# A change to a kernel

A Trainium2 kernel in raw Bass. Each change is traced through the code before it is run; then its result is given, and at the end why.

## The inputs

From the reference program:

~~~python
kernel_name = 'mk_adj_resnorm_d4_adj_r2_c570d3'
~~~

The reference program's inputs, by name, type and shape:

~~~text
x: float32 [128, 128, 256]
adj: float32 [128, 128, 128]
L0_gnn_W1: float32 [256, 256]
L0_gnn_b1: float32 [256]
L0_gnn_W2: float32 [256, 256]
L0_gnn_b2: float32 [256]
L0_gnn_W3: float32 [256, 256]
L0_gnn_b3: float32 [256]
L1_gnn_W1: float32 [512, 256]
L1_gnn_b1: float32 [512]
L1_gnn_gamma: float32 [512]
L1_gnn_beta: float32 [512]
L1_gnn_W2: float32 [256, 512]
L1_gnn_b2: float32 [256]
L2_gnn_W_qk: float32 [128, 256]
L2_gnn_W_v: float32 [256, 256]
L3_gnn_Wv: float32 [256, 256]
L3_gnn_bv: float32 [256]
L3_gnn_aw: float32 [512, 1]
L3_gnn_ab: float32 [1]
L3_gnn_Wk: float32 [3, 256, 256]
L3_gnn_bk: float32 [3, 256]
~~~

## The kernel

This version passes the check below. Parts that the changes do not touch are left out, as marked.

~~~python
from contextlib import ExitStack
import concourse.bass as bass
from concourse import mybir
ALU = mybir.AluOpType
ACT = mybir.ActivationFunctionType
AX = mybir.AxisListType
F32 = mybir.dt.float32
F32R = mybir.dt.float32r
P = 128
EPS = 1e-5
TINY = 1.1754944e-38
class Signal:
    def __init__(self, sem, per_pair):
        self.sem, self.per = sem, per_pair
    def at(self, pair, k=None):
        return pair * self.per + (self.per if k is None else k)
# ... lines 17 to 23 left out
):
    B, N, F = x.shape
    G = 2
    PAIRS = B // G
    FC = F // P
    DH = hyp_w1.shape[0]
    HC = DH // P
    QK = att_wqk.shape[0]
    DA = QK // 2
    QKV = QK + F
# ... lines 34 to 41 left out
    with ExitStack() as ctx:
        def sb(name, shape, dtype=F32):
            return ctx.enter_context(nc.sbuf_tensor(name, shape, dtype))
        def halves(name, shape):
            return sb(name + "_hi", shape, F32R), sb(name + "_lo", shape, F32R)
        def sem(name):
            return ctx.enter_context(nc.semaphore(name))
        def signal(name, per_pair=1):
            return Signal(sem(name), per_pair)
        ident = sb("ident", [P, P])
# ... lines 52 to 59 stand in the diff
        hyp_w1_nat = sb("hyp_w1_nat", [P, HC, F])
        hyp_w1T = halves("hyp_w1T", [P, FC, DH])
        hyp_b1_rows = sb("hyp_b1_rows", [P, DH])
        gamma_col = sb("gamma_col", [P, HC])
        beta_col = sb("beta_col", [P, HC])
        hyp_w2_nat = sb("hyp_w2_nat", [P, FC, DH])
        hyp_w2T = sb("hyp_w2T", [P, HC, F])
        hyp_w2g_raw = sb("hyp_w2g_raw", [P, HC, F])
        hyp_w2g = halves("hyp_w2g", [P, HC, F])
# ... lines 69 to 72 left out
        w_qkv = halves("w_qkv", [P, FC, QKV])
# ... lines 74 to 82 left out
        w_hop01 = halves("w_hop01", [P, FC, 2 * F])
        w_s_hop2 = halves("w_s_hop2", [P, FC, 2 + F])
# ... lines 85 to 87 left out
        x_in = sb("x_in", [P, G, F])
        adj_in = sb("adj_in", [P, G, N])
# ... lines 90 to 98 stand in the diff
        incT = sb("incT", [P, G, N])
        incT_w = sb("incT_w", [P, G, N + 2])
# ... lines 101 to 110 left out
        deg_inv = sb("deg_inv", [P, G])
        row_sum = sb("row_sum", [P, G])
        kxT = halves("kxT", [P, FC, G, N])
        h_pre = sb("h_pre", [P, G, DH])
        h_act = sb("h_act", [P, G, DH])
        z = sb("z", [P, G, DH])
        kzT = halves("kzT", [P, G, HC, N])
        xx = sb("xx", [P, G, F])
        r1_base = sb("r1_base", [P, G, F])
        r1 = sb("r1", [P, G, F])
        x2 = sb("x2", [P, G, F])
        adjT2 = sb("adjT2", [P, G, N])
        x2T = halves("x2T", [P, FC, G, N])
        qkv = sb("qkv", [P, G, QKV])
# ... lines 125 to 132 left out
        r2 = sb("r2", [P, G, F])
        x3 = sb("x3", [P, G, F])
        adjT3 = sb("adjT3", [P, G, N])
        x3T = halves("x3T", [P, FC, G, N])
# ... lines 137 to 145 left out
        y01 = sb("y01", [P, G, 2 * F])
# ... lines 147 to 150 left out
        r3 = sb("r3", [P, G, F])
        y_out = sb("y_out", [P, G, F])
        NORMS = ("ln0", "lnh", "ln1", "ln2", "ln3")
        stats = {n: sb(n + "_stats", [P, G, 6]) for n in NORMS}
# ... lines 155 to 161 left out
        bank = [[ctx.enter_context(nc.psum_tensor(f"layer{l}_{b}", [P, 512], F32)) for b in range(2)]
# ... lines 163 to 167 left out
        x_loaded, adj_loaded, y_stored = signal("x_loaded", 16), signal("adj_loaded", 16), signal("y_stored", 16)
        adjT_ps, ax_ps, h1_ps, s2_ps, as2_ps, s3_ps, gcn_ps = (
            signal(n) for n in ("adjT_ps", "ax_ps", "h1_ps", "s2_ps", "as2_ps", "s3_ps", "gcn_ps"))
        k_ps, kx_ps, hyp2_ps = (signal(n) for n in ("k_ps", "kx_ps", "hyp2_ps"))
        hyp1_ps, kz_ps = signal("hyp1_ps", 2), signal("kz_ps", 2)
        x2T_ps, ak_ps, score_ps, prob_ps = (signal(n) for n in ("x2T_ps", "ak_ps", "score_ps", "prob_ps"))
# ... lines 174 to 179 stand in the diff
        h1_sb, h2_sb, kz_hi, qkv_sb, s_y2_sb, y01_sb, relu_sb = (
            signal(n, 2) for n in ("h1_sb", "h2_sb", "kz_hi", "qkv_sb", "s_y2_sb", "y01_sb", "relu_sb"))
        edge_exp, prob_exp = signal("edge_exp", 4), signal("prob_exp")
        ax_lo, kx_lo, x2T_lo, x3T_lo, kz_lo = (
            signal("ax_lo"), signal("kx_lo"), signal("x2T_lo"), signal("x3T_lo"), signal("kz_lo", 2))
        inc_made = signal("inc_made", 2)
        size_floor, size_inv, deg_rhs_set = signal("size_floor"), signal("size_inv"), signal("deg_rhs_set", 2)
        incw_made = signal("incw_made", 2)
        deg_prep, deg_recip, deg_done = signal("deg_prep", 2), signal("deg_recip"), signal("deg_done", 2)
        hyp1_pre = signal("hyp1_pre", 2)
# ... lines 190 to 192 left out
        s_sb, s02_sb, e_maxed, y0_sb, rsum_eps, rsum_inv, hop1_sb, hop2_sb = (
            signal("s_sb"), signal("s02_sb"), signal("e_maxed"), signal("y0_sb"),
            signal("rsum_eps", 2), signal("rsum_inv"), signal("hop1_sb", 2), signal("hop2_sb", 2))
        summed = {n: signal(n + "_summed", 1 if n in ("ln0", "ln3") else 2) for n in NORMS if n != "lnh"}
        stated = {n: signal(n + "_stated", 2) for n in NORMS}
# ... lines 198 to 200 left out
        normed = {n: signal(n + "_normed", 2) for n in NORMS}
# ... lines 202 to 204 left out
        alpha_made = signal("alpha_made", 2)
        adj1_kept, adj2_kept, adj3_kept, x3_copied = (
            signal(n, 16) for n in ("adj1_kept", "adj2_kept", "adj3_kept", "x3_copied"))
        def later(pair):
            return not (isinstance(pair, int) and pair == 0)
# ... lines 210 to 214 left out
            for t in range(PAIRS, PAIRS + STAGES - 1):
                step(t, range(t - PAIRS + 1, STAGES))
# ... lines 217 to 223 stand in the diff
        for k in range(HOPS):
            const(w_hop_raw[:, :, k, :], dif_wk[k].rearrange("(c p) n -> p c n", p=P))
# ... lines 226 to 229 left out
        const(hyp_b1_rows[:], hyp_b1.partition_broadcast(P))
        const(ab_col[:], dif_ab.partition_broadcast(P))
        for dst, src, n in ((b1_col, gcn_b1, FC), (b2_col, gcn_b2, FC), (gamma_col, hyp_gamma, HC),
                            (beta_col, hyp_beta, HC), (bv_col, dif_bv, FC)):
# ... lines 234 to 243 left out
        def _(sp):
            for dst, src in const_dmas:
                sp.dma_start(dst, src).then_inc(consts_in, 16)
            def load(t):
                if later(t):
                    sp.wait_ge(adjT_ps.sem, adjT_ps.at(t - 1))
                sp.dma_start(adj_in[:], adj_pairs[t]).then_inc(adj_loaded.sem, 16)
                if later(t):
                    sp.wait_ge(ax_ps.sem, ax_ps.at(t - 1))
                    sp.wait_ge(x_b3_made.sem, x_b3_made.at(t - 1))
                sp.dma_start(x_in[:], x_pairs[t]).then_inc(x_loaded.sem, 16)
# ... lines 255 to 262 stand in the diff
                    load(p0 + 1)
                if 4 in on:
                    sp.wait_ge(normed["ln3"].sem, normed["ln3"].at(p4))
# ... lines 266 to 284 stand in the diff
                step(t, range(t + 1))
            with sp.Fori(STAGES, PAIRS - 1) as t:
# ... lines 287 to 289 left out
            sp.wait_ge(y_stored.sem, y_stored.at(PAIRS - 1))
        @block.tensor
        def _(pe):
            mm, turn = nc.tensor.matmul, nc.tensor.transpose
# ... lines 294 to 307 left out
            for o in range(FC):
                for c in range(FC):
                    last = turn(everything[6][:, o * F + c * P:o * F + (c + 1) * P],
# ... lines 311 to 320 left out
            for o in range(FC):
                last = mm(everything[7][:, F + 8:F + 10], bv_col[:, o:o + 1].to_broadcast([P, P]), aw_cols[:, :, o],
# ... lines 323 to 326 left out
            def turn_x(dst, src):
                for c in range(FC):
                    for g in range(G):
                        at = (c * G + g) * N
                        last = turn(dst[:, at:at + N], src[:, g, c * P:(c + 1) * P], ident[:])
                return last
            def nodes_mix(dst, src, mix):
                for c in range(FC):
                    for g in range(G):
                        at = (c * G + g) * N
                        last = mm(dst[:, at:at + N], src[:, g, c * P:(c + 1) * P], mix[:, g, :], start=True, stop=True)
                return last
            def mm3(dst, lhsT, rhs, start, stop):
                mm(dst, lhsT[0], rhs[0], start=start, stop=False)
                mm(dst, lhsT[0], rhs[1], start=False, stop=False)
                return mm(dst, lhsT[1], rhs[0], start=False, stop=stop)
            def part(pair, *at):
                return pair[0][at], pair[1][at]
            ALL = slice(None)
# ... lines 346 to 353 stand in the diff
                for h in range(HC):
# ... lines 355 to 360 stand in the diff
                    pe.wait_ge(incw_made.sem, incw_made.at(p1))
                    pe.wait_ge(deg_rhs_set.sem, deg_rhs_set.at(p1))
                    if later(p1):
                        pe.wait_ge(kz_lo.sem, kz_lo.at(p1 - 1, 1))
                    for g in range(G):
                        last = mm(bank[1][1][:, g * (N + 2):(g + 1) * (N + 2)], incT[:, g, :], incT_w[:, g, :],
                                  start=True, stop=True)
                    last.then_inc(k_ps.sem, 1)
                if 0 in on:
                    pe.wait_ge(adj_loaded.sem, adj_loaded.at(p0))
                    if later(p0):
                        pe.wait_ge(summed["ln0"].sem, summed["ln0"].at(p0 - 1))
                    for g in range(G):
                        last = turn(bank[0][0][:, g * N:(g + 1) * N], adj_in[:, g, :], ident[:])
                    last.then_inc(adjT_ps.sem, 1)
                if 3 in on:
                    pe.wait_ge(normed["ln2"].sem, normed["ln2"].at(p3))
# ... lines 378 to 380 left out
                if 1 in on:
                    pe.wait_ge(k_sb.sem, k_sb.at(p1))
                    pe.wait_ge(normed["ln0"].sem, normed["ln0"].at(p1))
                    if later(p1):
                        pe.wait_ge(summed["ln1"].sem, summed["ln1"].at(p1 - 1))
                    nodes_mix(bank[1][0], x1, kmat).then_inc(kx_ps.sem, 1)
                if 0 in on:
                    pe.wait_ge(adjT_sb.sem, adjT_sb.at(p0))
                    pe.wait_ge(x_loaded.sem, x_loaded.at(p0))
                    if later(p0):
                        pe.wait_ge(s3_sb.sem, s3_sb.at(p0 - 1))
# ... lines 392 to 411 stand in the diff
                        pe.wait_ge(prob_sb.sem, prob_sb.at(p2 - 1))
                    turn_x(bank[2][0], x2).then_inc(x2T_ps.sem, 1)
                if 0 in on:
                    pe.wait_ge(ax_lo.sem, ax_lo.at(p0))
                    for h in range(FC):
                        for c in range(FC):
                            last = mm3(bank[0][0][:, h * G * N:(h + 1) * G * N], part(w1, ALL, c, slice(h * P, (h + 1) * P)),
                                       part(axT, ALL, c, ALL, ALL), start=(c == 0), stop=(c == FC - 1))
                    last.then_inc(h1_ps.sem, 1)
                if 3 in on:
                    pe.wait_ge(s_y2_sb.sem, s_y2_sb.at(p3))
                    for g in range(G):
# ... lines 424 to 445 stand in the diff
                    pe.wait_ge(adj2_kept.sem, adj2_kept.at(p2))
                    for g in range(G):
                        last = mm(bank[2][1][:, g * DA:(g + 1) * DA], adjT2[:, g, :], qkv[:, g, DA:2 * DA],
                                  start=True, stop=True)
                    last.then_inc(ak_ps.sem, 1)
# ... lines 451 to 455 left out
                if 2 in on:
                    pe.wait_ge(scored.sem, scored.at(p2))
                    mm(bank[2][0][0:G, 0:N], score[:], ident[:], start=True, stop=True).then_inc(score_ps.sem, 1)
# ... lines 459 to 469 stand in the diff
                if 2 in on:
                    pe.wait_ge(prob_normed.sem, prob_normed.at(p2))
                    mm(bank[2][0][:, 0:G], prob_row[:], ident[0:G, 0:G], start=True, stop=True).then_inc(prob_ps.sem, 1)
                if 0 in on:
                    pe.wait_ge(s3_sb.sem, s3_sb.at(p0))
                    for g in range(G):
                        last = mm(bank[0][0][:, g * F:(g + 1) * F], adjT0[:, g, :], s3[:, g, :], start=True, stop=True)
# ... lines 477 to 487 stand in the diff
                        last = mm(bank[3][1][:, g * F:(g + 1) * F], alphaT[:, g, :], hop1[:, g, :],
                                  start=True, stop=True)
                    last.then_inc(hop2_ps.sem, 1)
            all_steps(pe, step)
        @block.scalar
        def _(act):
            def copy(dst, src):
                return nc.scalar.activation(dst, src, ACT.Copy)
            def flat(a):
                return a[:].rearrange("p a b c -> p (a b c)") if len(a.shape) == 4 else a[:].rearrange("p a b -> p (a b)")
            def normalise(n, p, dst, src):
                act.wait_ge(shifted[n].sem, shifted[n].at(p))
# ... lines 500 to 505 stand in the diff
            def step(t, on):
                p0, p1, p2, p3, p4 = t, t - 1, t - 2, t - 3, t - 4
                if 1 in on:
                    act.wait_ge(k_ps.sem, k_ps.at(p1))
                    if later(p1):
                        act.wait_ge(deg_done.sem, deg_done.at(p1 - 1))
                    copy(flat(kdeg), bank[1][1][:, 0:G * (N + 2)]).then_inc(k_sb.sem, 1)
# ... lines 513 to 520 left out
                if 1 in on:
                    act.wait_ge(kx_ps.sem, kx_ps.at(p1))
                    copy(flat(kxT[0]), bank[1][0][:]).then_inc(kx_hi.sem, 1)
                if 2 in on:
                    normalise("ln1", p2, x2, r1)
                if 0 in on:
                    act.wait_ge(ax_ps.sem, ax_ps.at(p0))
                    copy(flat(axT[0]), bank[0][1][:]).then_inc(ax_hi.sem, 1)
                if 3 in on:
                    for g in range(G):
# ... lines 531 to 549 stand in the diff
                    if later(p3):
                        act.wait_ge(e_maxed.sem, e_maxed.at(p3 - 1))
                    for g in range(G):
                        row = bank[3][0][:, g * N:(g + 1) * N]
                        nc.scalar.activation(e_pos[:, g, :], row, ACT.Exp,
                                             bias=s_col[:, g:g + 1]).then_inc(edge_exp.sem, 1)
                        nc.scalar.activation(e_neg[:, g, :], row, ACT.Exp, scale=0.2,
                                             bias=s_col02[:, g:g + 1]).then_inc(edge_exp.sem, 1)
                if 4 in on:
                    if later(p4):
# ... lines 560 to 576 stand in the diff
                if 1 in on:
                    keep_mixed(0, p1)
# ... lines 579 to 586 stand in the diff
                    act.wait_ge(max_found.sem, max_found.at(p2))
                    if later(p2):
                        act.wait_ge(prob_normed.sem, prob_normed.at(p2 - 1))
                    nc.scalar.activation(prob_e[:], bank[2][0][0:G, 0:N], ACT.Exp, bias=neg_max[:],
                                         accum_out=prob_sum[:]).then_inc(prob_exp.sem, 1)
                if 0 in on:
# ... lines 593 to 600 stand in the diff
            act.wait_ge(consts_in, CONSTS)
            all_steps(act, step)
        @block.vector
        def _(dve):
            v = nc.vector
            everything = bank[0] + bank[1] + bank[2] + bank[3]
            def split(pair, src):
                v.tensor_copy(pair[0], src).then_inc(split_hi, 1)
                splits[0] += 1
                dve.wait_ge(split_hi, splits[0])
                v.tensor_tensor(pair[1], src, pair[0].bitcast(F32), ALU.subtract).then_inc(split_lo, 1)
# ... lines 612 to 614 left out
            def whole(pair):
                form = "p a b -> p (a b)" if len(pair[0].shape) == 3 else "p a b c -> p (a b c)"
                return pair[0][:].rearrange(form), pair[1][:].rearrange(form)
# ... lines 618 to 622 left out
            for c in range(FC):
                split(rows(hyp_w1T, c), everything[c][:])
# ... lines 625 to 631 stand in the diff
            dve.wait_ge(weights_kept, 3)
            for h in range(HC):
                v.tensor_scalar(hyp_w2g_raw[:, h, :], hyp_w2T[:, h, :], gamma_col[:, h:h + 1], None,
                                ALU.mult).then_inc(gamma_in, 1)
            v.tensor_tensor(bk_tmp[:], bk_rows[:, 0, :], bk_rows[:, 1, :], ALU.add).then_inc(bias_summed, 1)
            dve.wait_ge(gamma_in, HC)
            split(whole(hyp_w2g), hyp_w2g_raw[:].rearrange("p a b -> p (a b)"))
# ... lines 639 to 647 left out
            v.tensor_tensor(s_const[:], s_part[:, 0:1], s_part[:, 1:2], ALU.add).then_inc(setup_done, 1)
            dve.wait_ge(setup_done, 6)
            v.tensor_tensor(s_const[:], s_const[:], ab_col[:], ALU.add).then_inc(setup_done, 1)
            dve.wait_ge(setup_done, SETUP)
            dve.wait_ge(split_lo, splits[0])
            dve.wait_ge(consts_set, 2)
            def trailing(done, dst, src, hi):
# ... lines 655 to 667 stand in the diff
                v.scalar_tensor_tensor(square_sum[n][:], half_sum[:, :, 0], EPS * size, half_sum[:, :, 1],
                                       ALU.add, ALU.add).then_inc(gap_taken[n].sem, 1)
                dve.wait_ge(gap_taken[n].sem, gap_taken[n].at(p, 1))
                v.scalar_tensor_tensor(neg_mean[n][:], mean_gap[n][:], 0.5, half_mean[:, :, 0],
                                       ALU.mult, ALU.subtract).then_inc(gap_used[n].sem, 1)
                v.scalar_tensor_tensor(gap_square[n][:], mean_gap[n][:], 0.25, mean_gap[n][:],
                                       ALU.mult, ALU.mult).then_inc(gap_used[n].sem, 1)
                dve.wait_ge(gap_used[n].sem, gap_used[n].at(p))
                v.scalar_tensor_tensor(var_eps[n][:], square_sum[n][:], 1.0 / size, gap_square[n][:],
                                       ALU.mult, ALU.add).then_inc(averaged[n].sem, 1)
# ... lines 678 to 682 left out
            def step(t, on):
                p0, p1, p2, p3, p4 = t, t - 1, t - 2, t - 3, t - 4
# ... lines 685 to 687 left out
                if 1 in on:
# ... lines 689 to 692 left out
                    v.reciprocal(deg_rec[:], deg_safe[:]).then_inc(deg_recip.sem, 1)
                    dve.wait_ge(deg_recip.sem, deg_recip.at(p1))
# ... lines 695 to 700 stand in the diff
                    dve.wait_ge(ax_hi.sem, ax_hi.at(p0))
                    trailing(ax_lo, flat(axT[1]), bank[0][1][:], flat(axT[0]))
                if 3 in on:
                    dve.wait_ge(s_y2_sb.sem, s_y2_sb.at(p3))
                    v.tensor_scalar(s_col[:], s_y2[:, :, 0], s_const[:], None, ALU.add).then_inc(s_sb.sem, 1)
# ... lines 706 to 727 stand in the diff
                        dve.wait_ge(alpha_made.sem, alpha_made.at(p3 - 1))
# ... lines 729 to 734 stand in the diff
                                               ALU.mult, ALU.add).then_inc(r1_based.sem, 1)
                if 0 in on:
                    dve.wait_ge(adjT_sb.sem, adjT_sb.at(p0))
# ... lines 738 to 743 stand in the diff
                    v.reciprocal(edge_inv[:], edge_size1[:]).then_inc(size_inv.sem, 1)
# ... lines 745 to 750 stand in the diff
                if 2 in on:
                    dve.wait_ge(ak_ps.sem, ak_ps.at(p2))
                    for g in range(G):
                        v.scalar_tensor_tensor(qak[:, g, :], bank[2][1][:, g * DA:(g + 1) * DA], INV_SCALE,
                                               qkv[:, g, 0:DA], ALU.mult, ALU.mult,
# ... lines 756 to 767 left out
                if 2 in on:
                    dve.wait_ge(prob_exp.sem, prob_exp.at(p2))
                    v.reciprocal(prob_inv[:], prob_sum[:]).then_inc(sum_inverted.sem, 1)
                    dve.wait_ge(sum_inverted.sem, sum_inverted.at(p2))
                    v.tensor_scalar(prob_row[:], prob_e[:], prob_inv[:], None, ALU.mult).then_inc(prob_normed.sem, 1)
                if 3 in on:
                    for g in range(G):
                        dve.wait_ge(hop1_ps.sem, hop1_ps.at(p3, g + 1))
                        v.tensor_scalar(sum_eps[:, g:g + 1], bank[3][g][:, F:F + 1], 1e-12, None,
# ... lines 777 to 782 stand in the diff
                                               y01[:, g, F:2 * F], ALU.mult, ALU.add).then_inc(hop1_sb.sem, 1)
# ... lines 784 to 806 stand in the diff
                    for g in range(G):
                        v.scalar_tensor_tensor(hop2[:, g, :], bank[3][1][:, g * F:(g + 1) * F], sum_inv[:, g:g + 1],
                                               y0[:, g, :], ALU.mult, ALU.add).then_inc(hop2_sb.sem, 1)
            all_steps(dve, step)
        @block.gpsimd
        def _(pool):
            gp = nc.gpsimd
            gp.memset(ident[:], 0.0).then_inc(ident_zero, 1)
            pool.wait_ge(ident_zero, 1)
            gp.affine_select(out=ident[:], in_=ident[:], compare_op=ALU.not_equal, fill=1.0, base=0,
                             pattern=[[-1, P]], channel_multiplier=1).then_inc(ident_made, 1)
            gp.memset(s_y2[:, :, 2 + F:], 1.0).then_inc(consts_set, 1)
            gp.memset(neg_half[:], -0.5).then_inc(consts_set, 1)
            pool.wait_ge(consts_set, 2)
# ... lines 821 to 826 stand in the diff
                    pool.wait_ge(normed[n].sem, normed[n].at(p - 1))
                gp.tensor_tensor(rstd[n][:], var_eps[n][:], neg_half[:], ALU.pow).then_inc(rooted[n].sem, 1)
                if n != "lnh":
                    pool.wait_ge(rooted[n].sem, rooted[n].at(p))
                    gp.tensor_tensor(shift[n][:], neg_mean[n][:], rstd[n][:], ALU.mult).then_inc(shifted[n].sem, 1)
            def step(t, on):
                p0, p1, p2, p3, p4 = t, t - 1, t - 2, t - 3, t - 4
                if 2 in on:
                    root("ln1", p2)
                if 1 in on:
                    pool.wait_ge(normed["ln0"].sem, normed["ln0"].at(p1))
                    if later(p1):
                        pool.wait_ge(r1_based.sem, r1_based.at(p1 - 1))
                    gp.tensor_tensor(flat(xx), flat(x1), flat(hyp_b2_rows), ALU.add).then_inc(xx_half.sem, 1)
                    pool.wait_ge(xx_half.sem, xx_half.at(p1))
                    gp.tensor_tensor(flat(xx), flat(xx), flat(x1), ALU.add).then_inc(xx_made.sem, 1)
                if 0 in on:
                    pool.wait_ge(x_loaded.sem, x_loaded.at(p0))
# ... lines 845 to 850 stand in the diff
                    root("ln3", p4)
                if 3 in on:
                    pool.wait_ge(e_maxed.sem, e_maxed.at(p3))
                    pool.wait_ge(adj3_kept.sem, adj3_kept.at(p3))
                    if later(p3):
                        pool.wait_ge(hop2_ps.sem, hop2_ps.at(p3 - 1))
# ... lines 857 to 862 stand in the diff
                    gp.tensor_tensor(y0[:], y01[:, :, 0:F], bk_sum[:], ALU.add).then_inc(y0_sb.sem, 1)
                if 2 in on:
                    root("ln2", p2)
                if 0 in on:
                    root("ln0", p0)
# ... lines 868 to 886 left out
~~~

## The check

Each version is built for the chip and then run in the instruction-level simulator with its race detector on. The run must end, and the outputs must be finite and agree with the reference within bounds. A version can fail by a data race, a semaphore race, a deadlock, NaN or inf, wrong values, a read of memory that it has not written, or a refusal by the build. The simulator fills memory that was never written with NaN and refuses most reads of bytes that still belong to an earlier tile.

## Change 1, to the kernel above

~~~diff
--- before.py
+++ after.py
@@ -52,8 +52,10 @@
         neg_half = sb("neg_half", [P, G])
         w1_raw = sb("w1_raw", [P, FC, F])
         w1 = halves("w1", [P, FC, F])
-        w2 = sb("w2", [P, FC, F])
-        w3 = sb("w3", [P, FC, F])
+        w2_raw = sb("w2_raw", [P, FC, F])
+        w2 = halves("w2", [P, FC, F])
+        w3_raw = sb("w3_raw", [P, FC, F])
+        w3 = halves("w3", [P, FC, F])
         b1_col = sb("b1_col", [P, FC])
         b2_col = sb("b2_col", [P, FC])
         b3_rows = sb("b3_rows", [P, G, F])
@@ -90,9 +92,11 @@
         adjT0 = sb("adjT0", [P, G, N])
         x_b3 = sb("x_b3", [P, G, F])
         axT = halves("axT", [P, FC, G, N])
-        h1T = sb("h1T", [P, FC, G, N])
+        h1T_raw = sb("h1T_raw", [P, FC, G, N])
+        h1T = halves("h1T", [P, FC, G, N])
         s2 = sb("s2", [P, G, F])
-        h2T = sb("h2T", [P, FC, G, N])
+        h2T_raw = sb("h2T_raw", [P, FC, G, N])
+        h2T = halves("h2T", [P, FC, G, N])
         s3 = sb("s3", [P, G, F])
         r0 = sb("r0", [P, G, F])
         x1 = sb("x1", [P, G, F])
@@ -174,6 +178,7 @@
         qkv_ps = signal("qkv_ps", 2)
         x3T_ps, s_row_ps, hop2_ps = (signal(n) for n in ("x3T_ps", "s_row_ps", "hop2_ps"))
         s_y2_ps, y01_ps, hop1_ps = signal("s_y2_ps", 2), signal("y01_ps", 2), signal("hop1_ps", 2)
+        h1_hi, h1_lo, h2_hi, h2_lo = (signal(n) for n in ("h1_hi", "h1_lo", "h2_hi", "h2_lo"))
         adjT_sb, ax_hi, s2_sb, s3_sb, k_sb, kx_hi, x2T_hi, x3T_hi = (
             signal(n) for n in (
                 "adjT_sb", "ax_hi", "s2_sb", "s3_sb", "k_sb", "kx_hi", "x2T_hi", "x3T_hi"))
@@ -217,7 +222,7 @@
         const_dmas = []
         def const(dst, src):
             const_dmas.append((dst, src))
-        for dst, src in ((w1_raw, gcn_w1), (w2, gcn_w2), (w3, gcn_w3), (hyp_w1_nat, hyp_w1), (hyp_w2_nat, hyp_w2),
+        for dst, src in ((w1_raw, gcn_w1), (w2_raw, gcn_w2), (w3_raw, gcn_w3), (hyp_w1_nat, hyp_w1), (hyp_w2_nat, hyp_w2),
                          (wv_nat, att_wv), (dif_wv_nat, dif_wv)):
             const(dst[:], src.rearrange("(c p) n -> p c n", p=P))
         const(wqk_nat[:], att_wqk)
@@ -255,8 +260,8 @@
             def step(t, on):
                 p0, p1, p2, p3, p4 = t, t - 1, t - 2, t - 3, t - 4
                 if 3 in on:
-                    if 4 in on:
-                        sp.wait_ge(summed["ln3"].sem, summed["ln3"].at(p4))
+                    if later(p3):
+                        sp.wait_ge(summed["ln3"].sem, summed["ln3"].at(p3 - 1))
                     sp.wait_ge(normed["ln2"].sem, normed["ln2"].at(p3))
                     sp.dma_start(x3_kept[:], x3[:]).then_inc(x3_copied.sem, 16)
                 if 0 in on and not (isinstance(p0, int) and p0 == PAIRS - 1):
@@ -266,19 +271,19 @@
                     sp.dma_start(out_pairs[p4], y_out[:]).then_inc(y_stored.sem, 16)
                 if 2 in on:
                     sp.wait_ge(ak_ps.sem, ak_ps.at(p2))
-                    if 3 in on:
-                        sp.wait_ge(alpha_made.sem, alpha_made.at(p3))
+                    if later(p2):
+                        sp.wait_ge(alpha_made.sem, alpha_made.at(p2 - 1))
                     sp.dma_start(adjT3[:], adjT2[:]).then_inc(adj3_kept.sem, 16)
                 if 1 in on:
-                    if 2 in on:
-                        sp.wait_ge(adj3_kept.sem, adj3_kept.at(p2))
+                    if later(p1):
+                        sp.wait_ge(adj3_kept.sem, adj3_kept.at(p1 - 1))
                     sp.wait_ge(adj1_kept.sem, adj1_kept.at(p1))
                     sp.dma_start(adjT2[:], adjT1[:]).then_inc(adj2_kept.sem, 16)
                 if 0 in on:
                     sp.wait_ge(gcn_ps.sem, gcn_ps.at(p0))
                     sp.wait_ge(deg_rhs_set.sem, deg_rhs_set.at(p0))
-                    if 1 in on:
-                        sp.wait_ge(adj2_kept.sem, adj2_kept.at(p1))
+                    if later(p0):
+                        sp.wait_ge(adj2_kept.sem, adj2_kept.at(p0 - 1))
                     sp.dma_start(adjT1[:], adjT0[:]).then_inc(adj1_kept.sem, 16)
             load(0)
             for t in range(STAGES):
@@ -346,8 +351,8 @@
             def weigh(dst, srcT, w):
                 for g in range(G):
                     for c in range(FC):
-                        last = mm(dst[:, g * F:(g + 1) * F], srcT[:, c, g, :], w[:, c, :],
-                                  start=(c == 0), stop=(c == FC - 1))
+                        last = mm3(dst[:, g * F:(g + 1) * F], part(srcT, ALL, c, g, ALL), part(w, ALL, c, ALL),
+                                   start=(c == 0), stop=(c == FC - 1))
                 return last
             def graph_mix(g, p):
                 pe.wait_ge(normed["lnh"].sem, normed["lnh"].at(p, g + 1))
@@ -355,6 +360,31 @@
                     last = mm(bank[1][1 - g][:, h * N:(h + 1) * N], z[:, g, h * P:(h + 1) * P], kmat[:, g, :],
                               start=True, stop=True)
                 last.then_inc(kz_ps.sem, 1)
+            def hyper_widen(g):
+                for c in range(FC):
+                    last = mm3(bank[1][1 - g][:, 0:DH], part(kxT, ALL, c, g, ALL), part(hyp_w1T, ALL, c, ALL),
+                               start=(c == 0), stop=(c == FC - 1))
+                return last
+            def hyper_narrow(g):
+                for h in range(HC):
+                    last = mm3(bank[1][0][:, g * F:(g + 1) * F], part(kzT, ALL, g, h, ALL), part(hyp_w2g, ALL, h, ALL),
+                               start=(h == 0), stop=(h == HC - 1))
+                return last
+            def attend(g):
+                for c in range(FC):
+                    last = mm3(bank[2][1 - g][:, 0:QKV], part(x2T, ALL, c, g, ALL), part(w_qkv, ALL, c, ALL),
+                               start=(c == 0), stop=(c == FC - 1))
+                return last
+            def score_and_last_hop(g):
+                for c in range(FC):
+                    last = mm3(bank[3][g][:, 0:2 + F], part(x3T, ALL, c, g, ALL), part(w_s_hop2, ALL, c, ALL),
+                               start=(c == 0), stop=(c == FC - 1))
+                return last
+            def first_hops(g):
+                for c in range(FC):
+                    last = mm3(bank[3][1 - g][:], part(x3T, ALL, c, g, ALL), part(w_hop01, ALL, c, ALL),
+                               start=(c == 0), stop=(c == FC - 1))
+                return last
             def step(t, on):
                 p0, p1, p2, p3, p4 = t, t - 1, t - 2, t - 3, t - 4
                 if 1 in on:
@@ -392,20 +422,16 @@
                     nodes_mix(bank[0][1], x_in, adjT0).then_inc(ax_ps.sem, 1)
                 if 3 in on:
                     pe.wait_ge(x3T_lo.sem, x3T_lo.at(p3))
+                    score_and_last_hop(0).then_inc(s_y2_ps.sem, 1)
+                if 3 in on:
                     if later(p3):
                         pe.wait_ge(hop2_sb.sem, hop2_sb.at(p3 - 1))
-                    for g in range(G):
-                        for c in range(FC):
-                            last = mm3(bank[3][g][:, 0:2 + F], part(x3T, ALL, c, g, ALL), part(w_s_hop2, ALL, c, ALL),
-                                       start=(c == 0), stop=(c == FC - 1))
-                        last.then_inc(s_y2_ps.sem, 1)
+                    score_and_last_hop(1).then_inc(s_y2_ps.sem, 1)
                 if 1 in on:
                     pe.wait_ge(kx_lo.sem, kx_lo.at(p1))
-                    for g in range(G):
-                        for c in range(FC):
-                            last = mm3(bank[1][1 - g][:, 0:DH], part(kxT, ALL, c, g, ALL), part(hyp_w1T, ALL, c, ALL),
-                                       start=(c == 0), stop=(c == FC - 1))
-                        last.then_inc(hyp1_ps.sem, 1)
+                    hyper_widen(0).then_inc(hyp1_ps.sem, 1)
+                if 1 in on:
+                    hyper_widen(1).then_inc(hyp1_ps.sem, 1)
                 if 2 in on:
                     pe.wait_ge(normed["ln1"].sem, normed["ln1"].at(p2))
                     if later(p2):
@@ -424,22 +450,17 @@
                         last = turn(bank[3][0][:, g * N:(g + 1) * N], s_y2[:, g, 1:2].to_broadcast([P, P]), ident[:])
                     last.then_inc(s_row_ps.sem, 1)
                 if 3 in on:
-                    for g in range(G):
-                        if g == 1:
-                            pe.wait_ge(edge_exp.sem, edge_exp.at(p3))
-                        for c in range(FC):
-                            last = mm3(bank[3][1 - g][:], part(x3T, ALL, c, g, ALL), part(w_hop01, ALL, c, ALL),
-                                       start=(c == 0), stop=(c == FC - 1))
-                        last.then_inc(y01_ps.sem, 1)
+                    first_hops(0).then_inc(y01_ps.sem, 1)
+                if 3 in on:
+                    pe.wait_ge(edge_exp.sem, edge_exp.at(p3))
+                    first_hops(1).then_inc(y01_ps.sem, 1)
                 if 2 in on:
                     pe.wait_ge(x2T_lo.sem, x2T_lo.at(p2))
-                    for g in range(G):
-                        for c in range(FC):
-                            last = mm3(bank[2][1 - g][:, 0:QKV], part(x2T, ALL, c, g, ALL), part(w_qkv, ALL, c, ALL),
-                                       start=(c == 0), stop=(c == FC - 1))
-                        last.then_inc(qkv_ps.sem, 1)
-                if 0 in on:
-                    pe.wait_ge(h1_sb.sem, h1_sb.at(p0))
+                    attend(0).then_inc(qkv_ps.sem, 1)
+                if 2 in on:
+                    attend(1).then_inc(qkv_ps.sem, 1)
+                if 0 in on:
+                    pe.wait_ge(h1_lo.sem, h1_lo.at(p0))
                     weigh(bank[0][1], h1T, w2).then_inc(s2_ps.sem, 1)
                 if 2 in on:
                     pe.wait_ge(qkv_sb.sem, qkv_sb.at(p2))
@@ -459,11 +480,11 @@
                 if 1 in on:
                     graph_mix(1, p1)
                 if 0 in on:
-                    pe.wait_ge(h2_sb.sem, h2_sb.at(p0))
+                    pe.wait_ge(h2_lo.sem, h2_lo.at(p0))
                     weigh(bank[0][1], h2T, w3).then_inc(s3_ps.sem, 1)
                 if 3 in on:
-                    pe.wait_ge(y01_sb.sem, y01_sb.at(p3))
-                    for g in range(G):
+                    for g in range(G):
+                        pe.wait_ge(y01_sb.sem, y01_sb.at(p3, 2 - g))
                         pe.wait_ge(alpha_made.sem, alpha_made.at(p3, g + 1))
                         mm(bank[3][g][:, 0:F + 1], alphaT[:, g, :], s_y2[:, g, 2:2 + F + 1],
                            start=True, stop=True).then_inc(hop1_ps.sem, 1)
@@ -477,11 +498,9 @@
                     last.then_inc(gcn_ps.sem, 1)
                 if 1 in on:
                     pe.wait_ge(kz_lo.sem, kz_lo.at(p1))
-                    for g in range(G):
-                        for h in range(HC):
-                            last = mm3(bank[1][0][:, g * F:(g + 1) * F], part(kzT, ALL, g, h, ALL), part(hyp_w2g, ALL, h, ALL),
-                                       start=(h == 0), stop=(h == HC - 1))
-                    last.then_inc(hyp2_ps.sem, 1)
+                    hyper_narrow(0)
+                if 1 in on:
+                    hyper_narrow(1).then_inc(hyp2_ps.sem, 1)
                 if 3 in on:
                     pe.wait_ge(hop1_sb.sem, hop1_sb.at(p3))
                     for g in range(G):
@@ -500,6 +519,17 @@
                 for g in range(G):
                     nc.scalar.activation(dst[:, g, :], src[:, g, :], ACT.Identity, bias=shift[n][:, g:g + 1],
                                          scale=rstd[n][:, g:g + 1]).then_inc(normed[n].sem, 1)
+            def rectify(g, p):
+                act.wait_ge(hyp1_pre.sem, hyp1_pre.at(p, g + 1))
+                if later(p):
+                    act.wait_ge(normed["lnh"].sem, normed["lnh"].at(p - 1, g + 1))
+                nc.scalar.activation(h_act[:, g, :], h_pre[:, g, :], ACT.Relu).then_inc(relu_sb.sem, 1)
+            def keep_hops(g, p):
+                act.wait_ge(y01_ps.sem, y01_ps.at(p, g + 1))
+                copy(y01[:, g, :], bank[3][1 - g][:]).then_inc(y01_sb.sem, 1)
+            def keep_qkv(g, p):
+                act.wait_ge(qkv_ps.sem, qkv_ps.at(p, g + 1))
+                copy(qkv[:, g, :], bank[2][1 - g][:, 0:QKV]).then_inc(qkv_sb.sem, 1)
             def keep_mixed(g, p):
                 act.wait_ge(kz_ps.sem, kz_ps.at(p, g + 1))
                 copy(kzT[0][:, g, :, :].rearrange("p h n -> p (h n)"), bank[1][1 - g][:]).then_inc(kz_hi.sem, 1)
@@ -531,19 +561,20 @@
                         act.wait_ge(s_y2_ps.sem, s_y2_ps.at(p3, g + 1))
                         copy(s_y2[:, g, 0:2 + F], bank[3][g][:, 0:2 + F]).then_inc(s_y2_sb.sem, 1)
                 if 1 in on:
-                    for g in range(G):
-                        act.wait_ge(hyp1_pre.sem, hyp1_pre.at(p1, g + 1))
-                        if later(p1):
-                            act.wait_ge(normed["lnh"].sem, normed["lnh"].at(p1 - 1, g + 1))
-                        nc.scalar.activation(h_act[:, g, :], h_pre[:, g, :], ACT.Relu).then_inc(relu_sb.sem, 1)
+                    rectify(0, p1)
+                if 1 in on:
+                    rectify(1, p1)
                 if 2 in on:
                     act.wait_ge(x2T_ps.sem, x2T_ps.at(p2))
                     copy(flat(x2T[0]), bank[2][0][:]).then_inc(x2T_hi.sem, 1)
                 if 0 in on:
                     act.wait_ge(h1_ps.sem, h1_ps.at(p0))
                     for c in range(FC):
-                        nc.scalar.activation(h1T[:, c, :, :], bank[0][0][:, c * G * N:(c + 1) * G * N], ACT.Relu,
+                        nc.scalar.activation(h1T_raw[:, c, :, :], bank[0][0][:, c * G * N:(c + 1) * G * N], ACT.Relu,
                                              bias=b1_col[:, c:c + 1]).then_inc(h1_sb.sem, 1)
+                if 0 in on:
+                    act.wait_ge(h1_sb.sem, h1_sb.at(p0))
+                    copy(flat(h1T[0]), flat(h1T_raw)).then_inc(h1_hi.sem, 1)
                 if 3 in on:
                     act.wait_ge(s_row_ps.sem, s_row_ps.at(p3))
                     act.wait_ge(s02_sb.sem, s02_sb.at(p3))
@@ -560,17 +591,17 @@
                         act.wait_ge(y_stored.sem, y_stored.at(p4 - 1))
                     normalise("ln3", p4, y_out, r3)
                 if 3 in on:
-                    for g in range(G):
-                        act.wait_ge(y01_ps.sem, y01_ps.at(p3, g + 1))
-                        if later(p3):
-                            act.wait_ge(y0_sb.sem, y0_sb.at(p3 - 1))
-                        copy(y01[:, g, :], bank[3][1 - g][:]).then_inc(y01_sb.sem, 1)
-                if 2 in on:
-                    for g in range(G):
-                        act.wait_ge(qkv_ps.sem, qkv_ps.at(p2, g + 1))
-                        if later(p2):
-                            act.wait_ge(summed["ln2"].sem, summed["ln2"].at(p2 - 1))
-                        copy(qkv[:, g, :], bank[2][1 - g][:, 0:QKV]).then_inc(qkv_sb.sem, 1)
+                    if later(p3):
+                        act.wait_ge(y0_sb.sem, y0_sb.at(p3 - 1))
+                    keep_hops(0, p3)
+                if 3 in on:
+                    keep_hops(1, p3)
+                if 2 in on:
+                    if later(p2):
+                        act.wait_ge(summed["ln2"].sem, summed["ln2"].at(p2 - 1))
+                    keep_qkv(0, p2)
+                if 2 in on:
+                    keep_qkv(1, p2)
                 if 0 in on:
                     act.wait_ge(s2_ps.sem, s2_ps.at(p0))
                     copy(flat(s2), bank[0][1][:]).then_inc(s2_sb.sem, 1)
@@ -579,8 +610,11 @@
                 if 0 in on:
                     act.wait_ge(as2_ps.sem, as2_ps.at(p0))
                     for c in range(FC):
-                        nc.scalar.activation(h2T[:, c, :, :], bank[0][0][:, c * G * N:(c + 1) * G * N], ACT.Relu,
+                        nc.scalar.activation(h2T_raw[:, c, :, :], bank[0][0][:, c * G * N:(c + 1) * G * N], ACT.Relu,
                                              bias=b2_col[:, c:c + 1]).then_inc(h2_sb.sem, 1)
+                if 0 in on:
+                    act.wait_ge(h2_sb.sem, h2_sb.at(p0))
+                    copy(flat(h2T[0]), flat(h2T_raw)).then_inc(h2_hi.sem, 1)
                 if 1 in on:
                     keep_mixed(1, p1)
                 if 2 in on:
@@ -593,8 +627,8 @@
                     act.wait_ge(s3_ps.sem, s3_ps.at(p0))
                     copy(flat(s3), bank[0][1][:]).then_inc(s3_sb.sem, 1)
                 if 2 in on:
-                    if 3 in on:
-                        act.wait_ge(x3_copied.sem, x3_copied.at(p3))
+                    if later(p2):
+                        act.wait_ge(x3_copied.sem, x3_copied.at(p2 - 1))
                     normalise("ln2", p2, x3, r2)
                 if 0 in on:
                     normalise("ln0", p0, x1, r0)
@@ -625,7 +659,8 @@
             for c in range(FC):
                 split(rows(w_qkv, c), everything[4 + c][:, 0:QKV])
             dve.wait_ge(consts_in, CONSTS)
-            split(whole(w1), w1_raw[:].rearrange("p a b -> p (a b)"))
+            for pair, raw in ((w1, w1_raw), (w2, w2_raw), (w3, w3_raw)):
+                split(whole(pair), raw[:].rearrange("p a b -> p (a b)"))
             for c in range(FC):
                 split(rows(w_hop01, c), w_hop_raw[:, c, 0:2, :].rearrange("p k n -> p (k n)"))
             split((w_s_hop2[0][:, :, 2:2 + F], w_s_hop2[1][:, :, 2:2 + F]), w_hop_raw[:, :, 2, :])
@@ -655,13 +690,16 @@
                 v.tensor_tensor(dst, src, hi.bitcast(F32), ALU.subtract).then_inc(done.sem, 1)
             def flat(a):
                 return a[:].rearrange("p a b c -> p (a b c)") if len(a.shape) == 4 else a[:].rearrange("p a b -> p (a b)")
-            def statistics(n, p, src, ready):
-                for g in range(G):
-                    ready(g)
-                    v.bn_stats(stats[n][:, g, :], src[:, g, :]).then_inc(stated[n].sem, 1)
+            def widened(g, p):
+                dve.wait_ge(hyp1_ps.sem, hyp1_ps.at(p, g + 1))
+                dve.wait_ge(deg_done.sem, deg_done.at(p))
+                v.scalar_tensor_tensor(h_pre[:, g, :], bank[1][1 - g][:, 0:DH], deg_inv[:, g:g + 1],
+                                       hyp_b1_rows[:], ALU.mult, ALU.add).then_inc(hyp1_pre.sem, 1)
+            def measure(n, g, src):
+                v.bn_stats(stats[n][:, g, :], src[:, g, :]).then_inc(stated[n].sem, 1)
+            def average(n, p, size):
                 half_mean = stats[n][:, :, 1::3]
                 half_sum = stats[n][:, :, 2::3]
-                size = src.shape[2]
                 dve.wait_ge(stated[n].sem, stated[n].at(p))
                 v.tensor_tensor(mean_gap[n][:], half_mean[:, :, 0], half_mean[:, :, 1], ALU.subtract)\
                     .then_inc(gap_taken[n].sem, 1)
@@ -695,6 +733,7 @@
                     v.tensor_tensor(deg_inv[:], deg_rec[:], deg_pos[:], ALU.mult).then_inc(deg_done.sem, 1)
                     dve.wait_ge(deg_done.sem, deg_done.at(p1, 1))
                     v.tensor_tensor(row_sum[:], deg_inv[:], deg[:, :, 0], ALU.mult).then_inc(deg_done.sem, 1)
+                if 1 in on:
                     dve.wait_ge(kx_hi.sem, kx_hi.at(p1))
                     trailing(kx_lo, flat(kxT[1]), bank[1][0][:], flat(kxT[0]))
                 if 0 in on:
@@ -706,22 +745,29 @@
                     dve.wait_ge(s_sb.sem, s_sb.at(p3))
                     v.tensor_scalar(s_col02[:], s_col[:], 0.2, None, ALU.mult).then_inc(s02_sb.sem, 1)
                 if 1 in on:
-                    for g in range(G):
-                        dve.wait_ge(hyp1_ps.sem, hyp1_ps.at(p1, g + 1))
-                        dve.wait_ge(deg_done.sem, deg_done.at(p1))
-                        v.scalar_tensor_tensor(h_pre[:, g, :], bank[1][1 - g][:, 0:DH], deg_inv[:, g:g + 1],
-                                               hyp_b1_rows[:], ALU.mult, ALU.add).then_inc(hyp1_pre.sem, 1)
+                    widened(0, p1)
+                if 1 in on:
+                    widened(1, p1)
                 if 2 in on:
                     dve.wait_ge(x2T_hi.sem, x2T_hi.at(p2))
                     trailing(x2T_lo, flat(x2T[1]), bank[2][0][:], flat(x2T[0]))
                 if 1 in on:
-                    statistics("lnh", p1, h_act, lambda g: dve.wait_ge(relu_sb.sem, relu_sb.at(p1, g + 1)))
+                    for g in range(G):
+                        dve.wait_ge(relu_sb.sem, relu_sb.at(p1, g + 1))
+                        measure("lnh", g, h_act)
+                if 1 in on:
+                    average("lnh", p1, DH)
                 if 4 in on:
                     dve.wait_ge(hop2_sb.sem, hop2_sb.at(p4))
                     dve.wait_ge(x3_copied.sem, x3_copied.at(p4))
                     v.scalar_tensor_tensor(flat(r3), flat(hop2), 0.0, flat(x3_kept), ALU.max, ALU.add)\
                         .then_inc(summed["ln3"].sem, 1)
-                    statistics("ln3", p4, r3, lambda g: dve.wait_ge(summed["ln3"].sem, summed["ln3"].at(p4)))
+                if 4 in on:
+                    dve.wait_ge(summed["ln3"].sem, summed["ln3"].at(p4))
+                    for g in range(G):
+                        measure("ln3", g, r3)
+                if 4 in on:
+                    average("ln3", p4, F)
                 if 3 in on:
                     dve.wait_ge(edge_exp.sem, edge_exp.at(p3))
                     if later(p3):
@@ -729,6 +775,7 @@
                     v.tensor_tensor(flat(e_max), flat(e_pos), flat(e_neg), ALU.max).then_inc(e_maxed.sem, 1)
                 if 1 in on:
                     normalise("lnh", p1, z, h_act)
+                if 1 in on:
                     dve.wait_ge(xx_made.sem, xx_made.at(p1))
                     for g in range(G):
                         v.scalar_tensor_tensor(r1_base[:, g, :], hyp_shift[:], row_sum[:, g:g + 1], xx[:, g, :],
@@ -738,6 +785,7 @@
                     for g in range(G):
                         v.tensor_scalar(incT[:, g, :], adjT0[:, g, :], 0.0, None, ALU.not_equal, ALU.add,
                                         accum_out=edge_size[:, g:g + 1]).then_inc(inc_made.sem, 1)
+                if 0 in on:
                     dve.wait_ge(inc_made.sem, inc_made.at(p0))
                     v.tensor_scalar(edge_size1[:], edge_size[:], 1.0, None, ALU.max).then_inc(size_floor.sem, 1)
                     dve.wait_ge(size_floor.sem, size_floor.at(p0))
@@ -745,6 +793,8 @@
                     dve.wait_ge(size_inv.sem, size_inv.at(p0))
                     v.tensor_tensor(incT_w[:, :, N], edge_inv[:], edge_size[:], ALU.mult).then_inc(deg_rhs_set.sem, 1)
                     v.tensor_copy(incT_w[:, :, N + 1], adjT0[:, :, 0]).then_inc(deg_rhs_set.sem, 1)
+                if 0 in on:
+                    dve.wait_ge(size_inv.sem, size_inv.at(p0))
                     for g in range(G):
                         v.tensor_scalar(incT_w[:, g, 0:N], incT[:, g, :], edge_inv[:, g:g + 1], None,
                                         ALU.mult).then_inc(incw_made.sem, 1)
@@ -777,6 +827,7 @@
                                         ALU.add).then_inc(rsum_eps.sem, 1)
                     dve.wait_ge(rsum_eps.sem, rsum_eps.at(p3))
                     v.reciprocal(sum_inv[:], sum_eps[:]).then_inc(rsum_inv.sem, 1)
+                if 3 in on:
                     dve.wait_ge(rsum_inv.sem, rsum_inv.at(p3))
                     for g in range(G):
                         v.scalar_tensor_tensor(hop1[:, g, :], bank[3][g][:, 0:F], sum_inv[:, g:g + 1],
@@ -784,23 +835,39 @@
                 if 2 in on:
                     dve.wait_ge(prob_ps.sem, prob_ps.at(p2))
                     v.tensor_copy(prob[:], bank[2][0][:, 0:G]).then_inc(prob_sb.sem, 1)
+                if 2 in on:
                     dve.wait_ge(prob_sb.sem, prob_sb.at(p2))
                     for g in range(G):
                         v.scalar_tensor_tensor(r2[:, g, :], qkv[:, g, QK:QKV], prob[:, g:g + 1], x2[:, g, :],
                                                ALU.mult, ALU.add).then_inc(summed["ln2"].sem, 1)
-                    statistics("ln2", p2, r2, lambda g: dve.wait_ge(summed["ln2"].sem, summed["ln2"].at(p2, g + 1)))
+                if 2 in on:
+                    for g in range(G):
+                        dve.wait_ge(summed["ln2"].sem, summed["ln2"].at(p2, g + 1))
+                        measure("ln2", g, r2)
+                if 2 in on:
+                    average("ln2", p2, F)
                 if 0 in on:
                     dve.wait_ge(gcn_ps.sem, gcn_ps.at(p0))
                     dve.wait_ge(x_b3_made.sem, x_b3_made.at(p0))
                     v.tensor_tensor(flat(r0), bank[0][0][:], flat(x_b3), ALU.add).then_inc(summed["ln0"].sem, 1)
-                    statistics("ln0", p0, r0, lambda g: dve.wait_ge(summed["ln0"].sem, summed["ln0"].at(p0)))
+                if 0 in on:
+                    dve.wait_ge(summed["ln0"].sem, summed["ln0"].at(p0))
+                    for g in range(G):
+                        measure("ln0", g, r0)
+                if 0 in on:
+                    average("ln0", p0, F)
                 if 1 in on:
                     dve.wait_ge(hyp2_ps.sem, hyp2_ps.at(p1))
                     dve.wait_ge(r1_based.sem, r1_based.at(p1))
                     for g in range(G):
                         v.scalar_tensor_tensor(r1[:, g, :], bank[1][0][:, g * F:(g + 1) * F], deg_inv[:, g:g + 1],
                                                r1_base[:, g, :], ALU.mult, ALU.add).then_inc(summed["ln1"].sem, 1)
-                    statistics("ln1", p1, r1, lambda g: dve.wait_ge(summed["ln1"].sem, summed["ln1"].at(p1, g + 1)))
+                if 1 in on:
+                    for g in range(G):
+                        dve.wait_ge(summed["ln1"].sem, summed["ln1"].at(p1, g + 1))
+                        measure("ln1", g, r1)
+                if 1 in on:
+                    average("ln1", p1, F)
                 if 3 in on:
                     dve.wait_ge(hop2_ps.sem, hop2_ps.at(p3))
                     dve.wait_ge(y0_sb.sem, y0_sb.at(p3))
@@ -821,6 +888,11 @@
             pool.wait_ge(consts_in, CONSTS)
             def flat(a):
                 return a[:].rearrange("p a b -> p (a b)")
+            def trailing(done, pair, src):
+                def whole(a):
+                    return a[:].rearrange("p a b c -> p (a b c)")
+                gp.tensor_tensor(whole(pair[1]), whole(src), whole(pair[0]).bitcast(F32), ALU.subtract)\
+                    .then_inc(done.sem, 1)
             def root(n, p):
                 pool.wait_ge(averaged[n].sem, averaged[n].at(p))
                 if later(p):
@@ -845,6 +917,12 @@
                     if later(p0):
                         pool.wait_ge(summed["ln0"].sem, summed["ln0"].at(p0 - 1))
                     gp.tensor_tensor(flat(x_b3), flat(x_in), flat(b3_rows), ALU.add).then_inc(x_b3_made.sem, 1)
+                if 0 in on:
+                    pool.wait_ge(h1_hi.sem, h1_hi.at(p0))
+                    trailing(h1_lo, h1T, h1T_raw)
+                if 0 in on:
+                    pool.wait_ge(h2_hi.sem, h2_hi.at(p0))
+                    trailing(h2_lo, h2T, h2T_raw)
                 if 1 in on:
                     root("lnh", p1)
                 if 4 in on:
@@ -857,6 +935,7 @@
                     for g in range(G):
                         gp.tensor_tensor(alphaT[:, g, :], e_max[:, g, :], adjT3[:, g, :],
                                          ALU.mult).then_inc(alpha_made.sem, 1)
+                if 3 in on:
                     pool.wait_ge(y01_sb.sem, y01_sb.at(p3))
                     if later(p3):
                         pool.wait_ge(hop2_sb.sem, hop2_sb.at(p3 - 1))
~~~

### Trace

Step 1. The diff, in order.
- SBUF: `w2`, `w3`, `h1T`, `h2T` become F32R hi/lo pairs, with new `w2_raw`, `w3_raw`, `h1T_raw`, `h2T_raw`.
- Signals `h1_hi`, `h1_lo`, `h2_hi`, `h2_lo`, one per pair.
- Const DMAs land in `w2_raw`, `w3_raw`.
- SP: `if k in on` guards become `later(...)`, with `p4` written as `p3 - 1` and so on.
- PE: `weigh` uses `mm3`; helpers `hyper_widen`, `hyper_narrow`, `attend`, `score_and_last_hop`, `first_hops`; `weigh` waits become `h1_lo`, `h2_lo`; `hop2_sb` moves to g = 1 of bank[3]; `y01_sb` is waited per g.
- ACT: helpers `rectify`, `keep_hops`, `keep_qkv`; Relu writes the raw buffers, followed by new copies to `h1T[0]`, `h2T[0]`; the `x3_copied` wait is rewritten.
- DVE: splits for `w2`, `w3`; `statistics` becomes `measure` and `average`; blocks are cut in two.
- Pool: new `trailing`; two new blocks between `x_b3` and `root("lnh", p1)`.

Step 2. Space and operands. `bank[0][1]` holds FC*G*N = 512 columns; `flat(axT[0])` matches it. With G = 2 and N = P = 128, FC = 2 and F = 256. Each `[P, FC, F]` or `[P, FC, G, N]` fp32 buffer is 2 KiB per partition. Four buffers become three each, so growth is 8 × 2 KiB = 16 KiB. Several allocations are left out, so the total cannot be formed. Pool's `trailing` reads and writes only SBUF (`h1T_raw`, `h1T`), so the Trainium skill's PSUM page, which bars GpSimd from PSUM, is respected.

Step 3. Are the new weight halves written before PE reads them? `for pair, raw in ((w1, w1_raw), (w2, w2_raw), (w3, w3_raw))` follows `dve.wait_ge(consts_in, CONSTS)`, and `dve.wait_ge(split_lo, splits[0])` counts all splits. PE's startup wait is left out, but `weigh` at t = 0 waits `h1_lo`, which follows `ax_lo`, sent by DVE only after that setup. That closes it.

Step 4. SP guards. At t = 3, `later(0)` is false and stage 4 was off. At t = 4, `p3 - 1 = 0 = p4`. The waits have equal values in the ramp; in the tail the extra waits name finished pairs. No change of meaning.

Step 5. bank[3] on PE. `score_and_last_hop(0)` writes `bank[3][0]` before the `hop2_sb` wait. Hop 2 lives in `bank[3][1]`, and g = 1 still waits `hop2_sb.at(p3 - 1)`. The earlier reader of `bank[3][0]`, `hop1`, signals `hop1_sb`, on which PE waited before hop 2 of the earlier pair. For hop 1, g = 0 waits `y01_sb.at(p3, 2)` and uses `bank[3][0]`, read by `keep_hops(1)`; g = 1 waits a lower value and uses `bank[3][1]`, read by `keep_hops(0)`. Both hold.

Step 6. Reuse of `h1T_raw`. Could the Relu of pair 1 overwrite it while Pool still reads pair 0? Relu waits `h1_ps.at(1)`, and PE issues that after pair 0's `weigh`, which waited `h1_lo.at(0)`. Ordered; `h2T_raw` has the same chain through `h2_lo`.

Step 7. The new Pool waits, queue order, at t = 0. Pool does `x_b3`, waits `h1_hi.at(0)`, subtracts, waits `h2_hi.at(0)`, subtracts, then `root("ln0", 0)`. ACT with stage 0 alone runs `adjT0` copy, ax copy, h1 Relu, h1 copy, s2 copy, h2 Relu, h2 copy, s3 copy, `normalise("ln0")`. Neither h1 nor h2 needs a root of this step. Trip 0 completes.

Step 8. Middle trip, t = 1, on = {0, 1}. Pool order: `xx`, `x_b3`, `pool.wait_ge(h1_hi.sem, h1_hi.at(1))`, then `pool.wait_ge(h2_hi.sem, h2_hi.at(p0))` for pair 1, value 2, and only afterwards `root("lnh", 0)`.
What does ACT do before `h2_hi`? For h1: `rectify(0)` and `rectify(1)` wait `hyp1_pre` from DVE, which does not need Pool; so `h1_hi` reaches 2. Next come `s2`, then `keep_mixed(0, p1)`, which waits `kz_ps.at(0, 1)`, and only then `h2T_raw` and `h2_hi`.
PE's `graph_mix(0, ...)` waits `normed["lnh"].at(0, 1)`. DVE makes it in `normalise("lnh", p1, z, h_act)`. Its body is left out; `root` shows that `rstd["lnh"]` and `rooted["lnh"]` come from Pool, for which that normalisation has evident need. On that reading: Pool waits `h2_hi`, ACT waits `kz_ps`, PE waits `normed["lnh"]`, DVE waits Pool. One link is unseen, so a fully printed cycle is sought.

Step 9. Trip t = 4, on = {0, 1, 2, 3, 4}, p0 = 4, p4 = 0. On ACT, `normalise("ln3", p4, y_out, r3)` precedes the h2 block. Its first line is `act.wait_ge(shifted[n].sem, shifted[n].at(p))`. The increment of `shifted["ln3"]` is in Pool's `root("ln3", p4)`, which stands after the `h2_hi.at(4)` wait. `h2_hi` is incremented by `copy(flat(h2T[0]), flat(h2T_raw)).then_inc(h2_hi.sem, 1)`, later in ACT's queue than that `normalise`.
So ACT waits for Pool's `shifted` and Pool waits for ACT's `h2_hi`. Every link is printed.

Step 10. Can either queue go round it? The PSUM page says ScalarE and GpSimdE queues are strict FIFO, and these are explicit `wait_ge` calls in each engine's program. Pool's cores may drift between consecutive instructions, yet none passes an unmet wait. Nor does another increment of `h2_hi` or `shifted["ln3"]` appear in printed code. Does t = 4 hold stages 0 and 4 together? SP prints `step(t, range(t + 1))`, then `Fori(STAGES, PAIRS - 1)`, so the pipeline fills before the loop; the cycle needs only PAIRS of five or more.

Step 11. Remaining places. DVE's split blocks keep their order; `widened` still waits `deg_done`, and the added second `size_inv` wait is already met. `keep_hops` and `keep_qkv` keep the `later` waits before g = 0, covering g = 1 on the same queue.

Step 12. Weighing. No race, unwritten read or illegal operand was found in the printed lines. The Pool `h2_hi` wait placed before `root("lnh")` and `root("ln3")` closes a wait cycle on every schedule: very probably at trip 1 through `kz_ps`, certainly by trip 4 through `shifted["ln3"]`. The forecast is that the run stops with engines waiting on each other.

Verdict before the run: it deadlocks (chance of passing: 3 in 100).

### Result

The version deadlocked.

~~~text
DeadlockException: Deadlock detected!
simulate(): machine quiescent with 62 timeline(s) still parked — deadlock:
  core 0 I-109: parked on SemWait { wait: SyncWait { sync_type: semaphore, id: 121, ant_name: Some("gcn_ps"), wait_mode: sem_ge_imm, wait_value: Some(2), wait_reg: None }, receive_overhead_ns: 0 }
  core 0 I-1545: parked on SemWait { wait: SyncWait { sync_type: semaphore, id: 126, ant_name: Some("kz_ps"), wait_mode: sem_ge_imm, wait_value: Some(1), wait_reg: None }, receive_overhead_ns: 8 }
  core 0 I-2125: parked on SemWait { wait: SyncWait { sync_type: semaphore, id: 217, ant_name: Some("lnh_rooted"), wait_mode: sem_ge_imm, wait_value: Some(1), wait_reg: None }, receive_overhead_ns: 7 }
[cut]
~~~

## Trying a fix

Step 8 found this cycle: `kz_ps` at 1 is ACT's `keep_mixed(0, p1)`, `lnh_rooted` at 1 the root that Pool has not issued, and `gcn_ps` at 2 waits downstream. The list is cut. The h2 subtraction must follow both roots, yet precede `root("ln2", p2)`.

~~~diff
--- before.py
+++ after.py
@@ -921,7 +921,4 @@
                     pool.wait_ge(h1_hi.sem, h1_hi.at(p0))
                     trailing(h1_lo, h1T, h1T_raw)
-                if 0 in on:
-                    pool.wait_ge(h2_hi.sem, h2_hi.at(p0))
-                    trailing(h2_lo, h2T, h2T_raw)
                 if 1 in on:
                     root("lnh", p1)
@@ -941,4 +938,7 @@
                         pool.wait_ge(hop2_sb.sem, hop2_sb.at(p3 - 1))
                     gp.tensor_tensor(y0[:], y01[:, :, 0:F], bk_sum[:], ALU.add).then_inc(y0_sb.sem, 1)
+                if 0 in on:
+                    pool.wait_ge(h2_hi.sem, h2_hi.at(p0))
+                    trailing(h2_lo, h2T, h2T_raw)
                 if 2 in on:
                     root("ln2", p2)
~~~

Pool now issues both roots before it waits for `h2_hi`, which opens the `kz_ps` and `shifted["ln3"]` cycles. `alphaT` and `y0` need only work ahead of h2. PE's weighing of h2 precedes its `prob_ps` matmul, so standing before `root("ln2", p2)` avoids a new cycle. The h1 wait needs no root that follows it. Counts and space are unchanged; left-out waits or a race hidden by the early stop remain a modest risk. Chance of passing: 90 in 100.

The patched version passed the check.

The run confirms that the h2 subtraction passes the check below `y0`, with both roots ahead of it; the patched version was not run on a chip. It cures the fault: Pool no longer waits for `h2_hi` in front of roots on which `h2_hi` depends. It gives up starting that subtraction before the waits of `alphaT` and `y0`. No run tested the `ln3` order apart from the `lnh` order.

## Why change 1 failed

The rule comes from the code: a queue must not wait on a signal whose producer depends on work later in that same queue. Before change 1 Pool had neither of the two new waits: PE took `h2T` straight from ACT through `h2_sb`, so the roots stood behind nothing of h2.

A chip would hang too, since these are unmet semaphore waits in program order.

The trace in hindsight. Right, and by the real cause. Step 8 decided it; its unseen link, DVE waiting for Pool, rested on a left-out body and is borne out by the parked `lnh_rooted` wait, though the message names no engine. Step 9 found a second cycle of the same wait at trip 4; the failing run stopped at trip 1, so that one was not reached, and the patched version removes it by issuing `root("ln3", p4)` first.
Step 4 is false in "in the tail the extra waits name finished pairs": there are none. Tail trips use `range(t - PAIRS + 1, STAGES)`, so every later stage is on whenever an earlier one is, and the old guards already held. That range is printed in `all_steps`, which ACT uses; the lines of SP's own tail are left out, and the same range is assumed there.

To carry over. When a new wait is put into an in-order engine program shared by pipeline stages, follow its producer through the other engines and check that none needs work standing later in that same program, in the first trip with two stages on as well as the full one.
